# A change to a kernel

A Trainium2 kernel in raw Bass. Each change is traced through the code before it is run; then its result is given, and at the end why.

## The inputs

The reference program's inputs, by name, type and shape:

~~~text
L0_attn_a_x: float32 [4, 1024, 128]
L0_attn_a_Wqkv: float32 [128, 384]
L0_attn_a_bqkv: float32 [384]
L0_attn_a_Wout: float32 [128, 128]
L0_attn_a_bout: float32 [128]
L0_attn_b_Wqkv_w: float32 [384, 128]
L0_attn_b_Wqkv_b: float32 [384]
L0_attn_b_out_w: float32 [128, 128]
L0_attn_b_out_b: float32 [128]
L0_attn_b_distance_decay: float32 [1]
L0_ffn_norm_w: float32 [128]
L0_ffn_w_macro: float32 [4, 128]
L0_ffn_w_micro: float32 [4, 2, 128]
L0_ffn_w1: float32 [8, 256, 128]
L0_ffn_w2: float32 [8, 128, 256]
L1_attn_a_W_qkvb: float32 [3088, 128]
L1_attn_a_W_o: float32 [128, 1024]
L1_attn_a_ln_g: float32 [128]
L1_attn_a_ln_b: float32 [128]
L1_ffn_base_w: float32 [128, 128]
L1_ffn_base_b: float32 [128]
L1_ffn_lora_A: float32 [128, 8]
L1_ffn_lora_B: float32 [8, 8, 128]
L1_ffn_router_w: float32 [8, 128]
L1_ffn_router_b: float32 [8]
~~~

## The kernel

This version passes the check below. Parts that the changes do not touch are left out, as marked.

~~~python
import math
from contextlib import ExitStack
import concourse.bass as bass
from concourse import mybir
ALU = mybir.AluOpType
ACT = mybir.ActivationFunctionType
F32 = mybir.dt.float32
BF16 = mybir.dt.bfloat16
I32 = mybir.dt.int32
AX = mybir.AxisListType.X
P = 128
D = 128
BATCH, SEQ = 4, 1024
TOK = BATCH * SEQ
TILES = TOK // P
TPB = SEQ // P
# ... lines 17 to 19 left out
BANK = 512
class Kit:
    def __init__(self, nc, stack, shared=None):
        self.nc, self.stack = nc, stack
        self.shared = shared
    def sb(self, name, shape, dt=F32):
        return self.stack.enter_context(self.nc.sbuf_tensor(name, shape, dt))
    def ps(self, name, shape):
        return self.stack.enter_context(self.nc.psum_tensor(name, shape, F32))
    def sem(self, name):
        return self.nc.alloc_semaphore(name)
def counter(engine, sem, base=0):
    count = [0]
    def link(ins):
        count[0] += 1
        ins.then_inc(sem, 1)
        engine.wait_ge(sem, base + count[0])
    link.count = count
    return link
def over(ap, n):
    return ap.unsqueeze(len(ap.shape)).to_broadcast(list(ap.shape) + [n])
def over_mid(ap, n):
    return ap.unsqueeze(1).to_broadcast([ap.shape[0], n, ap.shape[1]])
def layer_norm(nc, tag, X, XN, XT, ident, gain=None, shift=None):
    GROUP = 8
    STEPS = TILES // GROUP
# ... lines 46 to 53 left out
        turned_ps = k.ps(f"{tag}_turned_ps", [P, 2, GROUP, P])
# ... lines 55 to 60 left out
        turned = k.sem(f"{tag}_turned")
        copied = k.sem(f"{tag}_copied")
        block = stack.enter_context(nc.Block())
# ... lines 64 to 101 left out
            def _(pe):
                for s in range(STEPS):
                    pe.wait_ge(normed, s + 1)
                    if s >= 2:
                        pe.wait_ge(copied, s - 1)
                    for t in range(GROUP):
                        last = pe.transpose(turned_ps[:, s % 2, t, :], XN[:, GROUP * s + t, :], ident)
                    last.then_inc(turned, 1)
# ... lines 110 to 118 left out
        kk = Kit(nc, stack)
# ... lines 120 to 128 left out
        v_ps = kk.ps(f"{tag}_v_ps", [P, 2, 4, D])
        projected = kk.sem(f"{tag}_projected")
# ... lines 131 to 137 left out
        v_out = kk.sem(f"{tag}_v_out")
        block = stack.enter_context(nc.Block())
        UNITS = 2 * CH
# ... lines 141 to 202 left out
        def _(sp):
            for u in range(UNITS):
                c, w = divmod(u, 2)
                sp.wait_ge(part3, u + 1)
                sp.dma_start(parts_dram[w].rearrange("s f t -> f s t")[:, :, c * CHUNK:(c + 1) * CHUNK],
                             parts[:, u % 2, :, :]).then_inc(stored[u % 2], 16)
            for b in range(2):
                sp.wait_ge(stored[b], 16 * CH)
# ... lines 211 to 224 left out
            def _(dve):
                link = counter(dve, step_done)
                link(dve.tensor_reduce(longest[:, :], longest2[:, :, :], AX, ALU.max))
                dve.tensor_tensor(square[:, :], longest[:, 0:1], longest[:, 1:2], ALU.mult).then_inc(square_done, 1)
                dve.wait_ge(row_done, 1)
                dve.tensor_reduce(top[:, :], row_ps[:, :], AX, ALU.max).then_inc(top_done, 1)
                dve.wait_ge(top_done, 1)
                dve.tensor_scalar(wide[:, :], top[:, :], SAFE_SCORE ** 2, None, ALU.is_gt)
            @block.tensor
            def _(pe):
                pe.wait_ge(square_done, 1)
                pe.matmul(row_ps[:, :], square[:, :], ident[0:HEADS, 0:HEADS], start=True, stop=True).then_inc(row_done, 1)
def attend(nc, tag, V, parts_dram, tables, op, out_all, ident):
    QT = TPB
    UNITS = QT * GH
# ... lines 240 to 247 left out
        table = tables["buffer"]
# ... lines 249 to 267 left out
        negated = k.sem(f"{tag}_negated")
        exped = k.sem(f"{tag}_exped")
        turned = k.sem(f"{tag}_turned")
# ... lines 271 to 277 left out
        block = stack.enter_context(nc.Block())
# ... lines 279 to 463 left out
    UNITS = JT * GH
    NG = (HEADS // GH) * BATCH
    SLOTS = 3
# ... lines 467 to 482 left out
        block = stack.enter_context(nc.Block())
# ... lines 484 to 621 left out
        inv = k.sb(f"{tag}_inv", [P, TILES, HEADS])
        t_ps = k.ps(f"{tag}_t_ps", [P, 4, NH, P])
        turned = k.sem(f"{tag}_turned")
        inverted = k.sem(f"{tag}_inverted")
        normed = k.sem(f"{tag}_normed")
        block = stack.enter_context(nc.Block())
        @block.tensor
        def _(pe):
            for t in range(TILES):
                b, qt = divmod(t, TPB)
                if t >= 4:
                    pe.wait_ge(normed, t - 3)
                for hg in range(NH):
                    last = pe.transpose(t_ps[:, t % 4, hg, :], out_t[:, hg * BATCH + b, qt * P:(qt + 1) * P], ident)
                last.then_inc(turned, 1)
        @block.vector
        def _(dve):
            for t in range(TILES):
                heads = t_ps[:, t % 4, :, :].rearrange("p g (h e) -> p (g h) e", e=VW)
                dve.wait_ge(turned, t + 1)
                dve.reciprocal(inv[:, t, :], heads[:, :, HD]).then_inc(inverted, 1)
                dve.wait_ge(inverted, t + 1)
                dve.tensor_tensor(out_all[:, t, :].rearrange("p (h e) -> p h e", e=HD), heads[:, :, 0:HD],
                                  over(inv[:, t, :], HD), ALU.mult).then_inc(normed, 1)
def project_out(nc, tag, out_all, w_out, b_out, X, ident):
    with ExitStack() as stack:
# ... lines 648 to 650 left out
        y_ps = k.ps(f"{tag}_y_ps", [P, 2, 4, D])
        turned = k.sem(f"{tag}_turned")
        copied = k.sem(f"{tag}_copied")
        projected = k.sem(f"{tag}_projected")
        biased = k.sem(f"{tag}_biased")
        added = k.sem(f"{tag}_added")
        block = stack.enter_context(nc.Block())
        STEPS = TILES // 4
        @block.tensor
        def _(pe):
            def turn(s):
                if s >= 2:
                    pe.wait_ge(copied, s - 1)
                for t in range(4):
                    last = pe.transpose(t_ps[:, s % 2, t, :], out_all[:, 4 * s + t, :], ident)
                last.then_inc(turned, 1)
            turn(0)
            for s in range(STEPS):
# ... lines 669 to 673 left out
                for t in range(4):
                    last = pe.matmul(y_ps[:, s % 2, t, :], out_t[:, s % 2, t, :], w_out, start=True, stop=True)
                last.then_inc(projected, 1)
        @block.scalar
        def _(act):
            for s in range(STEPS):
                act.wait_ge(turned, s + 1)
                if s >= 2:
                    act.wait_ge(projected, s - 1)
                act.copy(out_t[:, s % 2, :, :], t_ps[:, s % 2, :, :]).then_inc(copied, 1)
        @block.vector
        def _(dve):
            for s in range(STEPS):
                x = X[:, 4 * s:4 * s + 4, :]
                dve.tensor_tensor(x, x, over_mid(b_out, 4), ALU.add).then_inc(biased, 1)
                dve.wait_ge(projected, s + 1)
                dve.wait_ge(biased, s + 1)
                dve.tensor_tensor(x, x, y_ps[:, s % 2, :, :], ALU.add).then_inc(added, 1)
# ... lines 692 to 701 left out
        def _(pool):
            pool.iota(whole[:, :], pattern=[[1, WIN]], base=-(SEQ - P), channel_multiplier=-1).then_inc(counted, 1)
        @block.vector
        def _(dve):
            dve.wait_ge(counted, 1)
            dve.tensor_copy(distance[:, :], whole[:, :]).then_inc(made, 1)
        @block.scalar
        def _(act):
            act.wait_ge(made, 1)
            act.activation(distance[:, :], distance[:, :], ACT.Abs).then_inc(made, 1)
def attention_layer(nc, tag, X, w, ident, parts_dram, head_of, attend_all):
    with ExitStack() as stack:
        k = Kit(nc, stack)
        XN = k.sb(f"{tag}_XN", [P, TILES, D])
        V = k.sb(f"{tag}_V", [P, TILES, D])
        longest2 = k.sb(f"{tag}_longest2", [HEADS, 2, TOK // CHUNK])
        wide = k.sb(f"{tag}_wide", [1, 1], I32)
        with ExitStack() as inner:
            XT = Kit(nc, inner).sb(f"{tag}_XT", [P, TOK])
# ... lines 721 to 732 left out
def alibi_attention(nc, tag, X, w, ident, parts_dram, head_of):
    def attend_all(wide, V, out):
        with ExitStack() as stack:
# ... lines 736 to 743 left out
                def _(dve):
                    for h, s in enumerate(alibi_slopes()):
                        dve.memset(slopes[:, h:h + 1], -s)
# ... lines 747 to 751 left out
            def general():
                with ExitStack() as inner:
                    table = Kit(nc, inner).sb(f"{tag}_table", [P, GH, WIN])
# ... lines 755 to 758 left out
def decay_attention(nc, tag, X, w, ident, parts_dram, head_of):
    def attend_all(wide, V, out):
        with ExitStack() as stack:
            k2 = Kit(nc, stack)
            table = k2.sb(f"{tag}_table", [P, 1, WIN])
# ... lines 764 to 770 left out
                    def _(act):
                        act.activation(rate[:, :], w["decay"], ACT.Abs).then_inc(rate_set, 1)
                        act.wait_ge(rate_set, 1)
                        act.mul(rate[:, :], rate[:, :], -1.0).then_inc(rate_set, 1)
                        act.wait_ge(rate_set, 2)
                        act.activation(table[:, 0, :], table[:, 0, :], ACT.Exp, scale=rate[:, 0:1])
# ... lines 777 to 785 left out
def centred_attention(nc, tag, X, ident, parts_dram, shift_dram, head_of):
    with ExitStack() as stack:
        k = Kit(nc, stack)
        XN = k.sb(f"{tag}_XN", [P, TILES, D])
        with ExitStack() as inner:
            XT = Kit(nc, inner).sb(f"{tag}_XT", [P, TOK])
# ... lines 792 to 798 left out
            def _(dve):
                dve.tensor_tensor(X[:, :, :], X[:, :, :], XN[:, :, :], ALU.add)
# ... lines 801 to 823 left out
        block = stack.enter_context(nc.Block())
# ... lines 825 to 847 left out
        def _(pe):
            for n in range(TOK // BANK):
                pe.wait_ge(squared, n // (SEQ // BANK) + 1)
                pe.matmul(norm_ps[:, n * BANK:(n + 1) * BANK], head_of, squares[:, n * BANK:(n + 1) * BANK],
                          start=True, stop=True).then_inc(norm2_done, 1)
# ... lines 853 to 866 left out
        def _(sp):
            for b, c in enumerate(cut):
                sp.wait_ge(part3, b + 1)
                sp.dma_start(parts_dram[0].rearrange("s f t -> f s t")[:, :, c], parts[:, :, c]).then_inc(stored, 16)
            for b, c in enumerate(cut):
                sp.wait_ge(shift_done, b + 1)
                sp.dma_start(shift_dram[:, c], shift[:, c]).then_inc(stored, 16)
            sp.wait_ge(stored, 16 * 2 * BATCH)
# ... lines 875 to 879 left out
GATES = GROUPS + EXPERTS
# ... lines 881 to 883 left out
def route(nc, tag, Z, ZT, combine, w, ident):
    GROUP = 8
    STEPS = TILES // GROUP
    with ExitStack() as stack:
# ... lines 888 to 904 left out
        turned_ps = k.ps(f"{tag}_turned_ps", [P, 2, GROUP, P])
# ... lines 906 to 911 left out
        turned = k.sem(f"{tag}_turned")
        copied = k.sem(f"{tag}_copied")
# ... lines 914 to 916 left out
        block = stack.enter_context(nc.Block())
        cut = [slice(GROUP * s, GROUP * (s + 1)) for s in range(STEPS)]
        @block.scalar
        def _(act):
            for s, c in enumerate(cut):
                act.activation(scratch[:, c, :], Z[:, c, :], ACT.Square).then_inc(squared, 1)
            for s, c in enumerate(cut):
                act.wait_ge(ms_ready, s + 1)
                act.activation(std[:, c], ms[:, c], ACT.Sqrt, bias=eps[:, 0:1],
                               scale=1.0 / D).then_inc(std_ready, 1)
            for s in range(STEPS):
                act.wait_ge(turned, s + 1)
                act.activation(ZT[:, GROUP * P * s:GROUP * P * (s + 1)],
                               turned_ps[:, s % 2, :, :].rearrange("p t q -> p (t q)"), ACT.Copy,
                               scale=w["norm"]).then_inc(copied, 1)
# ... lines 932 to 934 left out
        def _(pe):
            for s in range(STEPS):
# ... lines 937 to 939 left out
                for t in range(GROUP):
                    last = pe.transpose(turned_ps[:, s % 2, t, :], scratch[:, GROUP * s + t, :], ident)
                last.then_inc(turned, 1)
            for s in range(STEPS):
                pe.wait_ge(copied, s + 1)
                for t in range(GROUP * s, GROUP * (s + 1)):
                    last = pe.matmul(gate_ps[:, t * GATES:(t + 1) * GATES], ZT[:, t * P:(t + 1) * P], w["gates"],
                                     start=True, stop=True)
            last.then_inc(gated, 1)
        @block.vector
        def _(dve):
            link = counter(dve, step_done)
            link(dve.memset(eps[:], RMS_EPS))
            for s, c in enumerate(cut):
                dve.wait_ge(squared, s + 1)
                dve.tensor_reduce(ms[:, c], scratch[:, c, :], AX, ALU.add).then_inc(ms_ready, 1)
            for s, c in enumerate(cut):
                dve.wait_ge(std_ready, s + 1)
                link(dve.reciprocal(rstd[:, c], std[:, c]))
                dve.tensor_tensor(scratch[:, c, :], Z[:, c, :], over(rstd[:, c], D), ALU.mult).then_inc(normed, 1)
# ... lines 960 to 967 left out
            dve.tensor_tensor(fine, fine, over(top[:, :, 1:], PER_GROUP), ALU.subtract).then_inc(shifted, 1)
# ... lines 969 to 994 left out
            link(dve.tensor_tensor(rank[:, :, :], rank[:, :, :], best[:, :, :], ALU.mult))
            link(dve.tensor_tensor(second[:, :, :], fine[:, :, :, 1], fine[:, :, :, 0], ALU.is_gt))
            out = combine[:, :, :].rearrange("p t (g e) -> p t g e", e=PER_GROUP)
            link(dve.tensor_tensor(out[:, :, :, 1], rank[:, :, :], second[:, :, :], ALU.mult))
            link(dve.tensor_tensor(out[:, :, :, 0], rank[:, :, :], out[:, :, :, 1], ALU.subtract))
def experts(nc, tag, Z, ZT, combine, w):
    CT = CHUNK // P
    UP_BANKS = 4
    with ExitStack() as stack:
        k = Kit(nc, stack)
        hidden = k.sb(f"{tag}_hidden", [P, FT, CHUNK])
        weighted = k.sb(f"{tag}_weighted", [P, EXPERTS, D])
        mixed = k.sb(f"{tag}_mixed", [P, D])
        up_ps = k.ps(f"{tag}_up_ps", [P, UP_BANKS, BANK])
        down_ps = k.ps(f"{tag}_down_ps", [P, 2, EXPERTS, D])
# ... lines 1010 to 1015 left out
        block = stack.enter_context(nc.Block())
        @block.tensor
        def _(pe):
            with pe.Fori(0, TOK // CHUNK) as c:
                for f in range(FT):
                    if f >= UP_BANKS:
                        pe.wait_ge(silu_done, c * FT + (f - UP_BANKS + 1))
                    pe.matmul(up_ps[:, f % UP_BANKS, :], w["w1"][:, f * P:(f + 1) * P],
                              ZT[:, bass.ds(c * CHUNK, CHUNK)], start=True, stop=True).then_inc(up_done, 1)
                pe.wait_ge(silu_done, c * FT + FT)
                for t in range(CT):
                    pe.wait_ge(down_out, c * CT + (t + 1))
                    for e in range(EXPERTS):
                        for h in range(HALVES):
                            last = pe.matmul(down_ps[:, t % 2, e, :],
# ... lines 1031 to 1033 left out
                    last.then_inc(down_done, 1)
        @block.scalar
        def _(act):
            with act.Fori(0, TOK // CHUNK) as c:
                for f in range(FT):
                    act.wait_ge(up_done, c * FT + (f + 1))
                    act.activation(hidden[:, f, :], up_ps[:, f % UP_BANKS, :], ACT.Silu).then_inc(silu_done, 1)
        @block.vector
        def _(dve):
            dve.sem_inc(down_out, 2)
            with dve.Fori(0, TOK // CHUNK) as c:
                for t in range(CT):
                    n = c * CT + t
                    dve.wait_ge(down_done, n + 1)
                    gate = combine[:, bass.ds(n, 1), :].rearrange("p o e -> p (o e)")
                    dve.tensor_tensor(weighted[:, :, :], down_ps[:, t % 2, :, :], over(gate, D),
                                      ALU.mult).then_inc(down_out, 1)
                    dve.wait_ge(down_out, n + 3)
                    dve.tensor_reduce(mixed[:, :], weighted[:, :, :].rearrange("p e d -> p d e"), AX,
                                      ALU.add).then_inc(summed, 1)
                    dve.wait_ge(summed, n + 1)
                    z = Z[:, bass.ds(n, 1), :].rearrange("p o d -> p (o d)")
                    dve.tensor_tensor(z, z, mixed[:, :], ALU.add).then_inc(z_added, 1)
                    dve.wait_ge(z_added, n + 1)
def moe_ffn(nc, tag, X, w, ident):
    with ExitStack() as stack:
        k = Kit(nc, stack)
        Z = k.sb(f"{tag}_Z", [P, TILES, D])
        ZT = k.sb(f"{tag}_ZT", [P, TOK])
        combine = k.sb(f"{tag}_combine", [P, TILES, EXPERTS])
        layer_norm(nc, f"{tag}_ln", X, Z, None, ident)
        for loop in range(LOOPS):
            route(nc, f"{tag}_route{loop}", Z, ZT, combine, w, ident)
            experts(nc, f"{tag}_experts{loop}", Z, ZT, combine, w)
        with nc.Block() as block:
            @block.vector
            def _(dve):
                dve.tensor_tensor(X[:, :, :], X[:, :, :], Z[:, :, :], ALU.add)
STEPS = BATCH
FH, FD = 16, 64
FW = FH * FD
def fast_weights(nc, tag, X, w, ident):
    with ExitStack() as stack:
        k = Kit(nc, stack)
# ... lines 1078 to 1257 stand in the diff
    with ExitStack() as stack:
        k = Kit(nc, stack)
        XN = k.sb(f"{tag}_XN", [P, TILES, D])
        XT = k.sb(f"{tag}_XT", [P, TOK])
        layer_norm(nc, f"{tag}_ln", X, XN, XT, ident)
        small = k.sb(f"{tag}_small", [P, TILES, LE + LR])
        top = k.sb(f"{tag}_top", [P, TILES])
        gates = k.sb(f"{tag}_gates", [P, TILES, LE], BF16)
        outer = k.sb(f"{tag}_outer", [P, TILES, LE * LR])
        outer_t = k.sb(f"{tag}_outer_t", [LE * LR, 2, 4, P])
        small_ps = k.ps(f"{tag}_small_ps", [P, TILES, LE + LR])
        t_ps = k.ps(f"{tag}_t_ps", [LE * LR, 2, 4, P])
        y_ps = k.ps(f"{tag}_y_ps", [P, 2, 4, D])
        small_done = k.sem(f"{tag}_small_done")
        step_done = k.sem(f"{tag}_step_done")
        shifted = k.sem(f"{tag}_shifted")
        exped = k.sem(f"{tag}_exped")
        outer_done = k.sem(f"{tag}_outer_done")
        turned = k.sem(f"{tag}_turned")
        copied = k.sem(f"{tag}_copied")
        projected = k.sem(f"{tag}_projected")
        added = k.sem(f"{tag}_added")
        block = stack.enter_context(nc.Block())
        LSTEPS = TILES // 4
        @block.tensor
        def _(pe):
            for t in range(TILES):
                last = pe.matmul(small_ps[:, t, :], XT[:, t * P:(t + 1) * P], w["lora"][:, D:D + LE + LR],
                                 start=True, stop=True)
            last.then_inc(small_done, 1)
            def turn(s):
                if s >= 2:
                    pe.wait_ge(copied, s - 1)
                for t in range(4):
                    last = pe.transpose(t_ps[:, s % 2, t, :], outer[:, 4 * s + t, :], ident)
                last.then_inc(turned, 1)
            pe.wait_ge(outer_done, 1)
            turn(0)
            for s in range(LSTEPS):
                if s + 1 < LSTEPS:
                    turn(s + 1)
                pe.wait_ge(copied, s + 1)
                if s >= 2:
                    pe.wait_ge(added, s - 1)
                for t in range(4):
                    tile = 4 * s + t
                    pe.matmul(y_ps[:, s % 2, t, :], XT[:, tile * P:(tile + 1) * P], w["lora"][:, 0:D],
                              start=True, stop=False)
                    last = pe.matmul(y_ps[:, s % 2, t, :], outer_t[:, s % 2, t, :], w["lora_b"],
                                     start=False, stop=True)
                last.then_inc(projected, 1)
        @block.scalar
        def _(act):
            act.wait_ge(shifted, 1)
            act.activation(small[:, :, 0:LE], small[:, :, 0:LE], ACT.Exp).then_inc(exped, 1)
            for s in range(LSTEPS):
                act.wait_ge(turned, s + 1)
                if s >= 2:
                    act.wait_ge(projected, s - 1)
                act.copy(outer_t[:, s % 2, :, :], t_ps[:, s % 2, :, :]).then_inc(copied, 1)
        @block.vector
        def _(dve):
            link = counter(dve, step_done)
            dve.wait_ge(small_done, 1)
            logits, mid = small[:, :, 0:LE], small[:, :, LE:]
            link(dve.tensor_tensor(logits, small_ps[:, :, 0:LE], over_mid(w["router_b"], TILES), ALU.add))
            link(dve.tensor_scalar(mid, small_ps[:, :, LE:], LORA_SCALE, None, ALU.mult))
            link(dve.tensor_reduce(top[:, :], logits, AX, ALU.max))
            dve.tensor_tensor(logits, logits, over(top[:, :], LE), ALU.subtract).then_inc(shifted, 1)
            dve.wait_ge(exped, 1)
            link(dve.tensor_reduce(top[:, :], logits, AX, ALU.add))
            link(dve.reciprocal(top[:, :], top[:, :]))
            link(dve.tensor_tensor(gates[:, :, :], logits, over(top[:, :], LE), ALU.mult))
            dve.tensor_tensor(outer[:, :, :].rearrange("p t (e r) -> p t e r", r=LR), over(gates[:, :, :], LR),
                              mid.unsqueeze(2).to_broadcast([P, TILES, LE, LR]), ALU.mult).then_inc(outer_done, 1)
            for s in range(LSTEPS):
                x = X[:, 4 * s:4 * s + 4, :]
                link(dve.tensor_tensor(x, x, over_mid(w["base_b"], 4), ALU.add))
                dve.wait_ge(projected, s + 1)
                dve.tensor_tensor(x, x, y_ps[:, s % 2, :, :], ALU.add).then_inc(added, 1)
WEIGHTS = {
    "a": {"qkv": [P, 3 * D], "out": [P, D], "b_qk": [P, 2], "b_v": [D], "b_out": [D]},
# ... lines 1340 to 1344 left out
def load(nc, tag, k, dram, names):
# ... lines 1346 to 1349 left out
    with nc.Block() as block:
        @block.sync
        def _(sp):
            for n, shape in names.items():
                src = dram[f"{tag[0]}_{n}"]
                if len(shape) == 1:
                    src = src.partition_broadcast(P)
                dst = tiles[n][:, :, :] if len(shape) == 3 else tiles[n][:, :]
                sp.dma_start(dst, src).then_inc(loaded, 16)
            sp.wait_ge(loaded, 16 * len(names))
    return {n: (t[:, :, :] if len(names[n]) == 3 else t[:, :]) for n, t in tiles.items()}
def build(nc, t, out, stages=8, first=0):
    with ExitStack() as stack:
        k = Kit(nc, stack)
        X = k.sb("X", [P, TILES, D])
        ident = k.sb("ident", [P, P])
        parts_dram = nc.dram_tensor("qk_parts", [2, 3, D, TOK], BF16, kind="Internal").ap()
# ... lines 1367 to 1372 left out
            def _(sp):
                sp.dma_start(X[:, :, :], x_dram).then_inc(read, 16)
                sp.wait_ge(read, 16)
            @block.gpsimd
            def _(pool):
                pool.memset(ident[:, :], 0.0).then_inc(ident_set, 1)
                pool.wait_ge(ident_set, 1)
                pool.affine_select(out=ident[:, :], in_=ident[:, :], compare_op=ALU.not_equal, fill=1.0,
                                   base=0, pattern=[[-1, P]], channel_multiplier=1).then_inc(ident_set, 1)
# ... lines 1382 to 1403 left out
                        def _(dve):
                            dve.memset(before[:, :, :], 0.0).then_inc(zeroed, 1)
                            dve.wait_ge(zeroed, 1)
                            for g in range(1, GROUPS):
                                dve.memset(before[:, g, 0:g], 1.0)
# ... lines 1409 to 1424 left out
            def _(sp):
                sp.dma_start(out.rearrange("b (t p) d -> p (b t) d", p=P), X[:, :, :]).then_inc(written, 16)
                sp.wait_ge(written, 16)
def layout(i):
# ... lines 1429 to 1445 left out
    heads = np.asarray(i["L1_attn_a_W_qkvb"]).reshape(FH, 3 * FD + 1, D)
# ... lines 1447 to 1455 left out
def kernel(**inputs):
# ... lines 1457 to 1461 left out
    dram = {n: nc.dram_tensor(f"in_{n}", a.shape, mybir.dt.from_np(a.dtype), kind="ExternalInput").ap()
# ... lines 1463 to 1467 left out
~~~

## The check

Each version is built for the chip and then run in the instruction-level simulator with its race detector on. The run must end, and the outputs must be finite and agree with the reference within bounds. A version can fail by a data race, a semaphore race, a deadlock, NaN or inf, wrong values, a read of memory that it has not written, or a refusal by the build. The simulator fills memory that was never written with NaN and refuses most reads of bytes that still belong to an earlier tile. The race detector takes semaphore waits and drains, with what follows from them, as order. Queue order serves between TensorE's matmuls and transposes, except in the row-tile case below; on another engine it does not order a compute instruction's write after an earlier compute instruction's read, whatever the distance. It also counts as data races, when nothing orders them, two engines on one PSUM bank and 32-partition quadrant, reads included; two matmuls from different row tiles of one tiling mode into one bank and quadrant; and two Pool instructions in which different Q7 cores both read or both write the same 16 partitions, the cores being counted from each operand's start partition. A wait on an engine's compute instruction covers its earlier compute instructions. Most reads of SBUF or PSUM bytes last written under another tensor's name are refused, padding included.

## Change 1, to the kernel above

~~~diff
--- before.py
+++ after.py
@@ -1078,180 +1078,330 @@
         H = k.sb(f"{tag}_H", [P, TILES, D])
         HT = k.sb(f"{tag}_HT", [P, TOK])
         layer_norm(nc, f"{tag}_ln", X, H, HT, ident)
-        with ExitStack() as inner:
-            recur(nc, f"{tag}_recur", Kit(nc, inner), H, HT, w, ident)
+        recur(nc, f"{tag}_recur", H, HT[:, :], w, ident)
         layer_norm(nc, f"{tag}_ln2", H, H, None, ident, gain=w["ln_g"], shift=w["ln_b"])
         with nc.Block() as block:
             @block.vector
             def _(dve):
                 dve.tensor_tensor(X[:, :, :], X[:, :, :], H[:, :, :], ALU.add)
-def recur(nc, tag, k, H, HT, w, ident):
-    BT = TPB
-    ht = k.sb(f"{tag}_ht", [P, STEPS, P])
-    q = k.sb(f"{tag}_q", [P, STEPS, FW])
-    key = k.sb(f"{tag}_k", [P, STEPS, FW])
-    v = k.sb(f"{tag}_v", [P, STEPS, FW])
-    low = k.sb(f"{tag}_low", [P, 2, FW])
-    prod = k.sb(f"{tag}_prod", [P, STEPS, FW])
-    mixed = k.sb(f"{tag}_mixed", [P, 2, FW])
-    mixed_t = k.sb(f"{tag}_mixed_t", [P, FW // P, P])
-    inv_q = k.sb(f"{tag}_inv_q", [P, STEPS, FH])
-    inv_k = k.sb(f"{tag}_inv_k", [P, STEPS, FH])
-    beta = k.sb(f"{tag}_beta", [P, STEPS, FH])
-    kk = k.sb(f"{tag}_kk", [P, STEPS, STEPS, FH])
-    kq = k.sb(f"{tag}_kq", [P, STEPS, STEPS, FH])
-    lower = k.sb(f"{tag}_lower", [P, STEPS, STEPS, FH])
-    coef = k.sb(f"{tag}_coef", [P, STEPS, STEPS, FH])
-    term = k.sb(f"{tag}_term", [P, STEPS, FH])
-    qkv_ps = k.ps(f"{tag}_qkv_ps", [P, 2, FW])
-    beta_ps = k.ps(f"{tag}_beta_ps", [P, BANK])
-    turned_ps = k.ps(f"{tag}_turned_ps", [P, FW // P, P])
-    y_ps = k.ps(f"{tag}_y_ps", [P, BANK])
-    ht_set = k.sem(f"{tag}_ht_set")
-    projected = k.sem(f"{tag}_projected")
-    beta_done = k.sem(f"{tag}_beta_done")
-    beta_exp = k.sem(f"{tag}_beta_exp")
-    low_done = k.sem(f"{tag}_low_done")
-    chain = k.sem(f"{tag}_chain")
-    qk_out = k.sem(f"{tag}_qk_out")
-    v_out = k.sem(f"{tag}_v_out")
-    act_step = k.sem(f"{tag}_act_step")
-    mixed_done = k.sem(f"{tag}_mixed_done")
-    turned = k.sem(f"{tag}_turned")
-    copied = k.sem(f"{tag}_copied")
-    attended = k.sem(f"{tag}_attended")
-    added = k.sem(f"{tag}_added")
-    block = k.stack.enter_context(nc.Block())
-    UNITS = 3 * STEPS
-    @block.gpsimd
-    def _(pool):
-        with pool.Fori(0, BT) as bt:
-            pool.wait_ge(projected, bt * UNITS)
-            pool.wait_ge(beta_done, bt)
-            for s in range(STEPS):
-                pool.tensor_copy(ht[:, s, :], HT[:, bass.ds(bt * P + s * SEQ, P)]).then_inc(ht_set, 1)
-    @block.tensor
-    def _(pe):
-        with pe.Fori(0, BT) as bt:
-            pe.wait_ge(ht_set, bt * STEPS + STEPS)
-            for u in range(UNITS):
-                kind, s = divmod(u, STEPS)
-                pe.wait_ge(qk_out, bt * (2 * STEPS) + min(2 * STEPS, max(u - 1, 0)))
-                if u > 2 * STEPS + 1:
-                    pe.wait_ge(v_out, bt * STEPS + (u - 1 - 2 * STEPS))
-                if u < 2:
-                    pe.wait_ge(v_out, bt * STEPS)
+def recur(nc, tag, H, HT, w, ident):
+    with ExitStack() as stack:
+        k = Kit(nc, stack)
+        kk = k.sb(f"{tag}_kk", [P, STEPS, STEPS, TPB, FH])
+        kq = k.sb(f"{tag}_kq", [P, STEPS, STEPS, TPB, FH])
+        sums = k.sb(f"{tag}_sums", [P, 2, STEPS, TPB, FH])
+        dots(nc, f"{tag}_dots", HT, w, kk, kq, sums)
+        combine_values(nc, f"{tag}_values", H, HT, w, kk, kq, sums, ident)
+def heads(ap):
+    return ap.rearrange("p s (h e) -> p s h e", e=FD)
+def one(ap):
+    return ap.rearrange("p s o h -> p s (o h)")
+def stage_tokens(act, HT, ht, b):
+    src = HT.rearrange("p (s t) -> p s t", s=STEPS)[:, :, bass.ds(b * P, P)]
+    return act.copy(ht, src)
+def dots(nc, tag, HT, w, kk, kq, sums):
+    PAIR = 2 * STEPS
+    SLOTS = 4
+    ORDER = (("kk", 1), ("kk", 2), ("kq", 0), ("kq", 1), ("kq", 2), ("kq", 3))
+    with ExitStack() as stack:
+        k = Kit(nc, stack)
+        ht = k.sb(f"{tag}_ht", [P, 2, STEPS, P])
+        vecs = k.sb(f"{tag}_vecs", [P, 2, PAIR, FW])
+        low = k.sb(f"{tag}_low", [P, 2, FW])
+        prod = k.sb(f"{tag}_prod", [P, 2, STEPS, FW])
+        prod3 = k.sb(f"{tag}_prod3", [P, STEPS - 1, FW])
+        vec_ps = k.ps(f"{tag}_vec_ps", [P, SLOTS, FW])
+        ht_set = k.sem(f"{tag}_ht_set")
+        projected = k.sem(f"{tag}_projected")
+        negated = k.sem(f"{tag}_negated")
+        low_done = k.sem(f"{tag}_low_done")
+        vec_out = k.sem(f"{tag}_vec_out")
+        prod_done = k.sem(f"{tag}_prod_done")
+        reduced = k.sem(f"{tag}_reduced")
+        prod3_done = k.sem(f"{tag}_prod3_done")
+        block = stack.enter_context(nc.Block())
+        @block.tensor
+        def _(pe):
+            with pe.Fori(0, TPB // 2) as i:
+                for half in range(2):
+                    b = i * 2 + half
+                    pe.wait_ge(ht_set, b + 1)
+                    for u in range(PAIR):
+                        pe.wait_ge(vec_out, b * PAIR + (u + 1))
+                        at = (FW if u < STEPS else 0) + 0
+                        for c in range(FW // BANK):
+                            last = pe.matmul(vec_ps[:, u % SLOTS, c * BANK:(c + 1) * BANK],
+                                             ht[:, half, u % STEPS, :],
+                                             w["qkv"][:, at + c * BANK:at + (c + 1) * BANK],
+                                             start=True, stop=True)
+                        last.then_inc(projected, 1)
+        @block.scalar
+        def _(act):
+            def tile(b, half, last):
+                if not last:
+                    stage_tokens(act, HT, ht[:, 1 - half, :, :], b + 1).then_inc(ht_set, 1)
+                for u in range(PAIR):
+                    n = b * PAIR + (u + 1)
+                    act.wait_ge(projected, n)
+                    act.wait_ge(vec_out, n + 2)
+                    act.activation(low[:, u % 2, :], vec_ps[:, u % SLOTS, :], ACT.Relu,
+                                   scale=-1.0).then_inc(negated, 1)
+                    act.wait_ge(negated, n)
+                    act.activation(low[:, u % 2, :], low[:, u % 2, :], ACT.Exp,
+                                   scale=-1.0).then_inc(low_done, 1)
+            stage_tokens(act, HT, ht[:, 0, :, :], 0).then_inc(ht_set, 1)
+            tile(0, 0, False)
+            with act.Fori(0, TPB // 2 - 1) as i:
+                tile(i * 2 + 1, 1, False)
+                tile(i * 2 + 2, 0, False)
+            tile(TPB - 1, 1, True)
+        @block.gpsimd
+        def _(pool):
+            with pool.Fori(0, TPB // 2) as i:
+                for half in range(2):
+                    b = i * 2 + half
+                    for m, (kind, t) in enumerate(ORDER):
+                        other = t if kind == "kk" else STEPS + t
+                        n = t if kind == "kk" else t + 1
+                        pool.wait_ge(vec_out, b * PAIR + (other + 1 + SLOTS))
+                        pool.wait_ge(reduced, b * len(ORDER) + (m + 1))
+                        pool.tensor_tensor(prod[:, m % 2, 0:n, :], vecs[:, half, 0:n, :],
+                                           vecs[:, half, other:other + 1, :].to_broadcast([P, n, FW]),
+                                           ALU.mult).then_inc(prod_done, 1)
+        @block.vector
+        def _(dve):
+            dve.sem_inc(vec_out, SLOTS)
+            dve.sem_inc(reduced, 2)
+            def take(b, half, u):
+                dve.wait_ge(low_done, b * PAIR + (u + 1))
+                dve.scalar_tensor_tensor(out=vecs[:, half, u, :], in0=vec_ps[:, u % SLOTS, :], scalar=0.0,
+                                         in1=low[:, u % 2, :], op0=ALU.max, op1=ALU.add).then_inc(vec_out, 1)
+            def reduce(b, m):
+                kind, t = ORDER[m]
+                n = t if kind == "kk" else t + 1
+                dve.wait_ge(prod_done, b * len(ORDER) + (m + 1))
+                dst = (kk if kind == "kk" else kq)[:, t, 0:n, bass.ds(b, 1), :]
+                dve.tensor_reduce(one(dst), heads(prod[:, m % 2, 0:n, :]), AX, ALU.add).then_inc(reduced, 1)
+            def last_keys(b, half):
+                n = STEPS - 1
+                dve.tensor_tensor(prod3[:, :, :], vecs[:, half, 0:n, :],
+                                  vecs[:, half, n:n + 1, :].to_broadcast([P, n, FW]), ALU.mult).then_inc(prod3_done, 1)
+                for which in range(2):
+                    dve.tensor_reduce(one(sums[:, which, :, bass.ds(b, 1), :]),
+                                      heads(vecs[:, half, which * STEPS:(which + 1) * STEPS, :]), AX, ALU.add)
+                dve.wait_ge(prod3_done, b + 1)
+                dve.tensor_reduce(one(kk[:, n, 0:n, bass.ds(b, 1), :]), heads(prod3[:, :, :]), AX, ALU.add)
+            def tile(b, half):
+                for u in range(PAIR):
+                    take(b, half, u)
+                    if u == 0:
+                        dve.wait_ge(vec_out, b * PAIR + SLOTS)
+                        last_keys(b - 1, 1 - half)
+                    elif u <= len(ORDER):
+                        reduce(b - 1, u - 1)
+            for u in range(PAIR):
+                take(0, 0, u)
+            with dve.Fori(0, TPB // 2 - 1) as i:
+                tile(i * 2 + 1, 1)
+                tile(i * 2 + 2, 0)
+            tile(TPB - 1, 1)
+            dve.wait_ge(vec_out, TPB * PAIR + SLOTS)
+            last_keys(TPB - 1, 1)
+            for m in range(len(ORDER)):
+                reduce(TPB - 1, m)
+def combine_values(nc, tag, H, HT, w, kk, kq, sums, ident):
+    with ExitStack() as stack:
+        k = Kit(nc, stack)
+        ht = k.sb(f"{tag}_ht", [P, 2, STEPS, P])
+        v = k.sb(f"{tag}_v", [P, 2, STEPS, FW])
+        prod1 = k.sb(f"{tag}_prod1", [P, 2, 2, FW])
+        prod2 = k.sb(f"{tag}_prod2", [P, 2, 3, FW])
+        prod3 = k.sb(f"{tag}_prod3", [P, 4, FW])
+        mixed = k.sb(f"{tag}_mixed", [P, 2, FW])
+        mixed_t = k.sb(f"{tag}_mixed_t", [P, 2, FW // P, P])
+        beta = k.sb(f"{tag}_beta", [P, STEPS, TPB, FH])
+        lower = mixed[:, :, :].rearrange("p a (t r b h) -> p (a t) r b h", t=2, r=STEPS, b=TPB)
+        coef = k.sb(f"{tag}_coef", [P, STEPS, STEPS, TPB, FH])
+        term = k.sb(f"{tag}_term", [P, STEPS, TPB, FH])
+        v_ps = k.ps(f"{tag}_v_ps", [P, 2, FW])
+        turned_ps = k.ps(f"{tag}_turned_ps", [P, FW // P, P])
+        y_ps = k.ps(f"{tag}_y_ps", [P, 2, BANK])
+        beta_ps = y_ps[:, 1, :].rearrange("p (t h) -> p t h", h=FH)
+        beta_done = k.sem(f"{tag}_beta_done")
+        beta_exp = k.sem(f"{tag}_beta_exp")
+        chain = k.sem(f"{tag}_chain")
+        coef_done = k.sem(f"{tag}_coef_done")
+        ht_set = k.sem(f"{tag}_ht_set")
+        projected = k.sem(f"{tag}_projected")
+        v_out = k.sem(f"{tag}_v_out")
+        scaled = k.sem(f"{tag}_scaled")
+        scaled3 = k.sem(f"{tag}_scaled3")
+        summing = k.sem(f"{tag}_summing")
+        mixed_done = k.sem(f"{tag}_mixed_done")
+        turned = k.sem(f"{tag}_turned")
+        copied = k.sem(f"{tag}_copied")
+        attended = k.sem(f"{tag}_attended")
+        added = k.sem(f"{tag}_added")
+        block = stack.enter_context(nc.Block())
+        @block.tensor
+        def _(pe):
+            pe.sem_inc(turned, 2)
+            pe.sem_inc(attended, 2)
+            def project(b, half, s):
+                pe.wait_ge(v_out, b * STEPS + (s + 1))
                 for c in range(FW // BANK):
-                    at = kind * FW + c * BANK
-                    last = pe.matmul(qkv_ps[:, u % 2, c * BANK:(c + 1) * BANK], ht[:, s, :],
+                    at = 2 * FW + c * BANK
+                    last = pe.matmul(v_ps[:, s % 2, c * BANK:(c + 1) * BANK], ht[:, half, s, :],
                                      w["qkv"][:, at:at + BANK], start=True, stop=True)
                 last.then_inc(projected, 1)
-            for s in range(STEPS):
-                last = pe.matmul(beta_ps[:, s * FH:(s + 1) * FH], ht[:, s, :], w["qkv"][:, 3 * FW:3 * FW + FH],
+            def tile(b, half, final):
+                if not final:
+                    pe.wait_ge(ht_set, b + 2)
+                for t in range(STEPS):
+                    n = b * STEPS + (t + 1)
+                    pe.wait_ge(mixed_done, n + STEPS)
+                    pe.wait_ge(copied, n)
+                    for c in range(FW // P):
+                        last = pe.transpose(turned_ps[:, c, :], mixed[:, t % 2, c * P:(c + 1) * P], ident)
+                    last.then_inc(turned, 1)
+                    if not final:
+                        project(b + 1, 1 - half, t)
+                    pe.wait_ge(copied, n + 1)
+                    pe.wait_ge(added, n)
+                    for c in range(FW // P):
+                        last = pe.matmul(y_ps[:, t % 2, 0:D], mixed_t[:, t % 2, c, :], w["out"][:, c, :],
+                                         start=(c == 0), stop=(c == FW // P - 1))
+                    last.then_inc(attended, 1)
+            for t in range(TILES):
+                last = pe.matmul(beta_ps[:, t, :], HT[:, t * P:(t + 1) * P], w["qkv"][:, 3 * FW:3 * FW + FH],
                                  start=True, stop=True)
             last.then_inc(beta_done, 1)
+            pe.wait_ge(ht_set, 1)
+            for s in range(STEPS):
+                project(0, 0, s)
+            with pe.Fori(0, TPB // 2 - 1) as i:
+                tile(i * 2, 0, False)
+                tile(i * 2 + 1, 1, False)
+            tile(TPB - 2, 0, False)
+            tile(TPB - 1, 1, True)
+        @block.scalar
+        def _(act):
+            act.sem_inc(v_out, 2)
+            act.sem_inc(copied, 1)
+            def take_value(b, half, s):
+                act.wait_ge(projected, b * STEPS + (s + 1))
+                act.copy(v[:, half, s, :], v_ps[:, s % 2, :]).then_inc(v_out, 1)
+            def tile(b, half, final):
+                if not final:
+                    stage_tokens(act, HT, ht[:, 1 - half, :, :], b + 1).then_inc(ht_set, 1)
+                for t in range(STEPS):
+                    n = b * STEPS + (t + 1)
+                    act.wait_ge(turned, n + 2)
+                    act.wait_ge(attended, n)
+                    act.copy(mixed_t[:, t % 2, :, :], turned_ps[:, :, :]).then_inc(copied, 1)
+                    if not final:
+                        if t == 0:
+                            act.wait_ge(mixed_done, b * STEPS + STEPS)
+                        take_value(b + 1, 1 - half, t)
+            act.wait_ge(beta_done, 1)
+            act.activation(beta[:, :, :, :].rearrange("p s b h -> p (s b) h"), beta_ps[:, :, :], ACT.Exp,
+                           scale=-1.0).then_inc(beta_exp, 1)
+            stage_tokens(act, HT, ht[:, 0, :, :], 0).then_inc(ht_set, 1)
+            for s in range(STEPS):
+                take_value(0, 0, s)
+            with act.Fori(0, TPB // 2 - 1) as i:
+                tile(i * 2, 0, False)
+                tile(i * 2 + 1, 1, False)
+            tile(TPB - 2, 0, False)
+            tile(TPB - 1, 1, True)
+        def of_tile(b, t, n):
+            return over(one(coef[:, t, 0:n, bass.ds(b, 1), :]), FD)
+        @block.gpsimd
+        def _(pool):
+            pool.wait_ge(coef_done, 1)
+            with pool.Fori(0, TPB // 2) as i:
+                for half in range(2):
+                    b = i * 2 + half
+                    for t, prod in ((1, prod1), (2, prod2)):
+                        pool.wait_ge(v_out, b * STEPS + (t + 3))
+                        pool.tensor_tensor(heads(prod[:, half, :, :]), heads(v[:, half, 0:t + 1, :]),
+                                           of_tile(b, t, t + 1), ALU.mult).then_inc(scaled, 1)
+        @block.vector
+        def _(dve):
+            dve.sem_inc(mixed_done, STEPS)
+            dve.sem_inc(added, 2)
+            link = counter(dve, chain)
+            link(dve.reciprocal(sums[:, :, :, :, :], sums[:, :, :, :, :]))
+            inv_k, inv_q = sums[:, 0, :, :, :], sums[:, 1, :, :, :]
+            link(dve.tensor_scalar(inv_q, inv_q, FD ** -0.5, None, ALU.mult))
             for t in range(STEPS):
-                pe.wait_ge(mixed_done, bt * STEPS + (t + 1))
-                pe.wait_ge(copied, bt * STEPS + t)
-                for c in range(FW // P):
-                    last = pe.transpose(turned_ps[:, c, :], mixed[:, t % 2, c * P:(c + 1) * P], ident)
-                last.then_inc(turned, 1)
-                pe.wait_ge(copied, bt * STEPS + (t + 1))
-                pe.wait_ge(added, bt * STEPS + t)
-                for c in range(FW // P):
-                    last = pe.matmul(y_ps[:, 0:D], mixed_t[:, c, :], w["out"][:, c, :], start=(c == 0),
-                                     stop=(c == FW // P - 1))
-                last.then_inc(attended, 1)
-    @block.scalar
-    def _(act):
-        with act.Fori(0, BT) as bt:
-            for u in range(UNITS):
-                kind, s = divmod(u, STEPS)
-                act.wait_ge(projected, bt * UNITS + (u + 1))
-                if kind == 2:
-                    act.copy(v[:, s, :], qkv_ps[:, u % 2, :]).then_inc(v_out, 1)
-                    continue
-                act.wait_ge(qk_out, bt * (2 * STEPS) + max(u - 1, 0))
-                act.activation(low[:, u % 2, :], qkv_ps[:, u % 2, :], ACT.Relu, scale=-1.0).then_inc(act_step, 1)
-                act.wait_ge(act_step, bt * (2 * STEPS) + (u + 1))
-                act.activation(low[:, u % 2, :], low[:, u % 2, :], ACT.Exp, scale=-1.0).then_inc(low_done, 1)
-            act.wait_ge(beta_done, bt + 1)
-            act.activation(beta[:, :, :], beta_ps[:, 0:STEPS * FH].rearrange("p (s h) -> p s h", h=FH), ACT.Exp,
-                           scale=-1.0).then_inc(beta_exp, 1)
+                for table, inv, n in ((kk, inv_k, t), (kq, inv_q, t + 1)):
+                    if n:
+                        row = table[:, t, 0:n, :, :]
+                        link(dve.tensor_tensor(row, row, inv_k[:, 0:n, :, :], ALU.mult))
+                        link(dve.tensor_tensor(row, row, inv[:, t:t + 1, :, :].to_broadcast([P, n, TPB, FH]), ALU.mult))
+            dve.wait_ge(beta_exp, 1)
+            link(dve.tensor_scalar(beta[:, :, :, :], beta[:, :, :, :], 1.0, None, ALU.add))
+            link(dve.reciprocal(beta[:, :, :, :], beta[:, :, :, :]))
+            def by(table, t, s):
+                return table[:, t, s:s + 1, :, :].to_broadcast([P, s + 1, TPB, FH])
             for t in range(STEPS):
-                act.wait_ge(turned, bt * STEPS + (t + 1))
-                act.wait_ge(attended, bt * STEPS + t)
-                act.copy(mixed_t[:, :, :], turned_ps[:, :, :]).then_inc(copied, 1)
-    def heads(ap):
-        return ap.rearrange("p s (h e) -> p s h e", e=FD)
-    @block.vector
-    def _(dve):
-        LINKS = 79
-        with dve.Fori(0, BT) as bt:
-            link = counter(dve, chain, bt * LINKS)
-            for u in range(2 * STEPS):
-                kind, s = divmod(u, STEPS)
-                dve.wait_ge(low_done, bt * (2 * STEPS) + (u + 1))
-                dve.scalar_tensor_tensor(out=(q, key)[kind][:, s, :], in0=qkv_ps[:, u % 2, :], scalar=0.0,
-                                         in1=low[:, u % 2, :], op0=ALU.max, op1=ALU.add).then_inc(qk_out, 1)
-            dve.wait_ge(qk_out, bt * (2 * STEPS) + 2 * STEPS)
-            for src, inv in ((q, inv_q), (key, inv_k)):
-                link(dve.tensor_reduce(inv[:, :, :], heads(src[:, :, :]), AX, ALU.add))
-                link(dve.reciprocal(inv[:, :, :], inv[:, :, :]))
-            link(dve.tensor_scalar(inv_q[:, :, :], inv_q[:, :, :], FD ** -0.5, None, ALU.mult))
-            dve.wait_ge(beta_exp, bt + 1)
-            link(dve.tensor_scalar(beta[:, :, :], beta[:, :, :], 1.0, None, ALU.add))
-            link(dve.reciprocal(beta[:, :, :], beta[:, :, :]))
-            for t in range(STEPS):
-                for dots, other, inv, n in ((kk, key, inv_k, t), (kq, q, inv_q, t + 1)):
-                    if n == 0:
-                        continue
-                    link(dve.tensor_tensor(prod[:, 0:n, :], key[:, 0:n, :],
-                                           other[:, t:t + 1, :].to_broadcast([P, n, FW]), ALU.mult))
-                    link(dve.tensor_reduce(dots[:, t, 0:n, :], heads(prod[:, 0:n, :]), AX, ALU.add))
-                    link(dve.tensor_tensor(dots[:, t, 0:n, :], dots[:, t, 0:n, :], inv_k[:, 0:n, :], ALU.mult))
-                    link(dve.tensor_tensor(dots[:, t, 0:n, :], dots[:, t, 0:n, :],
-                                           inv[:, t:t + 1, :].to_broadcast([P, n, FH]), ALU.mult))
-            for t in range(STEPS):
-                link(dve.tensor_copy(lower[:, t, t, :], beta[:, t, :]))
+                link(dve.tensor_copy(lower[:, t, t, :, :], beta[:, t, :, :]))
+                if t:
+                    link(dve.memset(lower[:, t, 0:t, :, :], 0.0))
                 for s in range(t):
-                    n = s + 1
-                    by = kk[:, t, s:s + 1, :].to_broadcast([P, n, FH])
-                    if s == 0:
-                        link(dve.memset(lower[:, t, 0:t, :], 0.0))
-                    link(dve.tensor_tensor(term[:, 0:n, :], lower[:, s, 0:n, :], by, ALU.mult))
-                    link(dve.tensor_tensor(lower[:, t, 0:n, :], lower[:, t, 0:n, :], term[:, 0:n, :],
-                                           ALU.subtract))
+                    link(dve.tensor_tensor(term[:, 0:s + 1, :, :], lower[:, s, 0:s + 1, :, :], by(kk, t, s), ALU.mult))
+                    link(dve.tensor_tensor(lower[:, t, 0:s + 1, :, :], lower[:, t, 0:s + 1, :, :],
+                                           term[:, 0:s + 1, :, :], ALU.subtract))
                 if t:
-                    link(dve.tensor_tensor(lower[:, t, 0:t, :], lower[:, t, 0:t, :],
-                                           beta[:, t:t + 1, :].to_broadcast([P, t, FH]), ALU.mult))
+                    link(dve.tensor_tensor(lower[:, t, 0:t, :, :], lower[:, t, 0:t, :, :],
+                                           beta[:, t:t + 1, :, :].to_broadcast([P, t, TPB, FH]), ALU.mult))
             for t in range(STEPS):
                 for s in range(t, -1, -1):
-                    n = s + 1
-                    by = kq[:, t, s:s + 1, :].to_broadcast([P, n, FH])
-                    if s == t:
-                        link(dve.tensor_tensor(coef[:, t, 0:n, :], lower[:, s, 0:n, :], by, ALU.mult))
-                    else:
-                        link(dve.tensor_tensor(term[:, 0:n, :], lower[:, s, 0:n, :], by, ALU.mult))
-                        link(dve.tensor_tensor(coef[:, t, 0:n, :], coef[:, t, 0:n, :], term[:, 0:n, :], ALU.add))
-                n = t + 1
-                if t == 0:
-                    dve.wait_ge(v_out, bt * STEPS + STEPS)
-                dve.wait_ge(turned, bt * STEPS + max(t - 1, 0))
-                by = over(coef[:, t, 0:n, :], FD)
-                dst = mixed[:, t % 2:t % 2 + 1, :] if t == 0 else prod[:, 0:n, :]
-                scaled = dve.tensor_tensor(heads(dst), heads(v[:, 0:n, :]), by, ALU.mult)
-                for r in range(1, n):
-                    link(scaled)
-                    a = prod[:, 0, :] if r == 1 else mixed[:, t % 2, :]
-                    scaled = dve.tensor_tensor(mixed[:, t % 2, :], a, prod[:, r, :], ALU.add)
-                scaled.then_inc(mixed_done, 1)
-                dve.wait_ge(mixed_done, bt * STEPS + (t + 1))
-            for t in range(STEPS):
-                dve.wait_ge(attended, bt * STEPS + (t + 1))
-                h = H[:, bass.ds(bt + t * BT, 1), :].rearrange("p o d -> p (o d)")
-                dve.tensor_tensor(h, h, y_ps[:, 0:D], ALU.add).then_inc(added, 1)
-            assert link.count[0] == LINKS, link.count[0]
+                    dst = coef[:, t, 0:s + 1, :, :] if s == t else term[:, 0:s + 1, :, :]
+                    link(dve.tensor_tensor(dst, lower[:, s, 0:s + 1, :, :], by(kq, t, s), ALU.mult))
+                    if s < t:
+                        link(dve.tensor_tensor(coef[:, t, 0:s + 1, :, :], coef[:, t, 0:s + 1, :, :],
+                                               term[:, 0:s + 1, :, :], ALU.add))
+            dve.sem_inc(coef_done, 1)
+            def add_output(b, t):
+                dve.wait_ge(attended, b * STEPS + (t + 3))
+                h = H[:, bass.ds(t * TPB + b, 1), :].rearrange("p o d -> p (o d)")
+                dve.tensor_tensor(h, h, y_ps[:, t % 2, 0:D], ALU.add).then_inc(added, 1)
+            def tile(b, half, first):
+                def room(t):
+                    dve.wait_ge(turned, b * STEPS + (t + 1))
+                dve.wait_ge(v_out, b * STEPS + 3)
+                room(0)
+                dve.tensor_tensor(heads(mixed[:, 0:1, :]), heads(v[:, half, 0:1, :]), of_tile(b, 0, 1),
+                                  ALU.mult).then_inc(mixed_done, 1)
+                if not first:
+                    add_output(b - 1, STEPS - 1)
+                dve.wait_ge(v_out, b * STEPS + (STEPS + 2))
+                dve.tensor_tensor(heads(prod3[:, :, :]), heads(v[:, half, :, :]), of_tile(b, 3, 4),
+                                  ALU.mult).then_inc(scaled3, 1)
+                dve.wait_ge(scaled, b * 2 + 1)
+                room(1)
+                dve.tensor_tensor(mixed[:, 1, :], prod1[:, half, 0, :], prod1[:, half, 1, :], ALU.add).then_inc(mixed_done, 1)
+                add_output(b, 0)
+                dve.wait_ge(scaled3, b + 1)
+                dve.tensor_tensor(prod3[:, 0:2, :], prod3[:, 0:2, :], prod3[:, 2:4, :], ALU.add).then_inc(summing, 1)
+                dve.wait_ge(scaled, b * 2 + 2)
+                dve.tensor_tensor(prod2[:, half, 0, :], prod2[:, half, 0, :], prod2[:, half, 1, :], ALU.add).then_inc(summing, 1)
+                dve.wait_ge(summing, b * 2 + 2)
+                room(2)
+                dve.tensor_tensor(mixed[:, 0, :], prod2[:, half, 0, :], prod2[:, half, 2, :], ALU.add).then_inc(mixed_done, 1)
+                add_output(b, 1)
+                room(3)
+                dve.tensor_tensor(mixed[:, 1, :], prod3[:, 0, :], prod3[:, 1, :], ALU.add).then_inc(mixed_done, 1)
+                add_output(b, 2)
+            dve.wait_ge(coef_done, 1)
+            tile(0, 0, True)
+            with dve.Fori(0, TPB // 2 - 1) as i:
+                tile(i * 2 + 1, 1, False)
+                tile(i * 2 + 2, 0, False)
+            tile(TPB - 1, 1, False)
+            add_output(TPB - 1, STEPS - 1)
 LE, LR = 8, 8
 LORA_SCALE = 16 / LR
 def lora_ffn(nc, tag, X, w, ident):
~~~

### Trace

1. Hunks in order.
- `fast_weights`: drops the inner Kit and calls `recur` with `HT[:, :]`.
- Old `recur` removed, with its 79-link DVE chain and Fori waits.
- New `recur`: `kk`, `kq`, `sums`, then two blocks.
- `dots`: PE projects keys, then queries, into 4 slots of `vec_ps`; ACT makes `low`; DVE fills `vecs` and reduces; Pool multiplies.
- `combine_values`: `v_ps` 2 slots, `turned_ps`, `y_ps` with `beta_ps` inside it, `lower` inside `mixed`, 15 semaphores.

2. PSUM. `vec_ps` is 4 x 1024 x 4 = 16384 bytes, all 8 banks, two per slot. Second block: `v_ps` 8192 + `turned_ps` 4096 + `y_ps` 4096 = 16384. `beta_ps` is 32 x 16 = 512 floats, exactly bank 1 of `y_ps`. Each fits.

3. SBUF. X, H, HT 49152; ident 512; kk 8192, kq 8192, sums 4096: 70144. `dots`: ht 4096 + vecs 65536 + low 8192 + prod 32768 + prod3 12288 = 122880. `combine_values`: 4096 + 32768 + 16384 + 24576 + 16384 + 8192 + 8192 + 2048 + 8192 + 2048 = 122880, the same. With qkv 3088 x 4 = 12352, out 4096 and two broadcast vectors 1024, the total is 210496. By the Trainium skill's SBUF page about 208 KiB = 212992 is usable. That leaves about 2,300 bytes. Other resident tensors stand in left-out lines, so this is tight but not shown to overflow.

4. `dots`, PE against DVE. PE waits `vec_out >= b*8+u+1`, with 4 given by `sem_inc`. u=0..3 of tile 0 pass at once; u=4 needs 5, one take, freeing slot 0. At b=3, u=0 it needs 25, so 21 takes, the last being tile 2 u=4, also slot 0. ACT's Relu reads that slot before the take, which waits `low_done`. Closed.

5. `low`. ACT waits `vec_out >= n+2`: n=3 (u=2) needs 5, so take 0 has finished with `low` slot 0. Exp waits `negated >= n`. Closed.

6. `ht` in `dots`. ACT writes `ht[1-half]` for b+1 at the start of tile b, after `projected >= 8b`, so PE has finished tile b-1 there. PE waits `ht_set >= b+1`. The last stage call is for b+1 = 7, columns 896 to 1023 of each step: in bounds.

7. Pool. m=0 (kk,1) needs `vec_out >= 8b+6`: takes 0 and 1. m=5 (kq,3) needs 8b+12: all eight. `reduced >= 6b+m+1` with 2 given means 6b+m-1 reductions, exactly the one that freed `prod[m%2]`. Does this deadlock? `reduce(b-1,5)` at u=6 of tile b needs Pool's last product of b-1, which needs only takes of b-1 and earlier reductions. No cycle.

8. Can `take(b,half,0)` overwrite `vecs` while DVE's unsignalled `sums` reductions of tile b-2 still read it? Those sit in tile b-1 at u=0, and `prod3_done` does not cover them. The take waits `low_done >= 8b+1`; ACT got there through `vec_out >= 8b+3`, which is 8b-1 takes, up to take (b-1,6), later on DVE than the reductions. A wait on an engine's compute instruction covers its earlier compute instructions, so this is ordered. Pool's reads of b-2 ended before `reduce(b-2,5)` in tile b-1.

9. `prod3` in `dots`: rewritten after `vec_out >= 8b+4`, all takes of tile b-1, which follow the previous reduction on the queue. For the last tile the wait is 68. Closed, and those takes are also the RAW order for `last_keys`.

10. Is every table entry read also written? kk[t,s] for s<t: t=1,2 by Pool and `reduce`, t=3 by `last_keys`. kq[t,s] for s<=t by m=2..5. The normalising rows use 0:n only; `by` reads s<t or s<=t. `sums[0]` is keys (u 0..3, columns at FW), `sums[1]` queries. `lower[t,0:t]` gets a memset, the diagonal a copy. The recurrence matches the removed arithmetic, widened by TPB.

11. `lower` aliases `mixed`: 2 x 2 x 4 x 8 x 16 = 2048 elements, the (a t) strides 1024 and 512 merge. Both are one tensor, so no foreign name is read. Every link waits, so coefficients are finished before `sem_inc(coef_done,1)` and before `mixed` is written.

12. `beta_ps`. 32 matmuls of 16 columns, each a group of its own. The first output matmul into bank 1 (t=1) waits `copied >= 3`, two ACT copies, both after ACT's beta Exp. Bank collision with ACT is excluded.

13. Values. `project(b+1,..,t)` waits `v_out >= 4(b+1)+t+1`, with 2 given: the copy two back, same `v_ps` slot. ACT writes `v[1-half]` after `mixed_done >= 4b+4`, i.e. all mixed results of tile b-1 (4 given). DVE had waited `scaled` for that tile, so Pool's reads are over as well.

14. Pool `prod1`/`prod2`: written at b after `v_out >= 4b+4` and 4b+5; the v copy for b lies behind `mixed_done >= 4b`, tile b-2 finished. So DVE's reads of `prod1[half]` and `prod2[half]` are over.

15. DVE `prod3` in values: does its write at b follow the read for t=3 of b-1? `add_output(b-1,3)` comes first and waits `attended >= 4b+2`, 4b real ones; PE's matmul for it followed that `mixed_done`. Ordered. `scaled3 >= b+1`, then `summing >= 2b+2`, cover both in-place adds.

16. `mixed`: `room(t)` waits `turned >= 4b+t+1`, 2 given, so the transpose two back is done. `y_ps`: `added >= n`, 2 given, same pattern. `turned_ps`: `copied >= n`, 1 given. `mixed_t`: ACT's `attended >= n`. For b=0,t=2: 3 turned, 3 attended and 3 added, each one real, all attainable.

17. Cycle test at the tile edge: DVE mixed(b,0) needs v copy (b,0), made in ACT's tile b-1. PE tile b needs `ht_set >= b+2`, ACT's first act of tile b. DVE's `add_output(b,0)` needs PE t=0, whose projection waits only on older copies. The last tile passes `final=True`, with no projections or stages unmatched; `add_output(7,3)` waits 34 = 32+2. Terminates.

18. Legality. Pool touches SBUF only. DVE sources have one PSUM operand at most. Broadcasts have at most three free dims. The full `sums` reciprocal has four contiguous dims that merge; the Trainium skill does not say whether the builder merges them. The nine added semaphores count against the 256 on the core, of which some are reserved; the total cannot be formed.

19. Forecast: no order or value fault was found. The riskiest access is the rewrite of `vecs` over the unsignalled reductions, closed by `act.wait_ge(vec_out, n + 2)`. The remaining risk is a build refusal over space, semaphores or dims.

Verdict before the run: it passes the check (chance of passing: 80 in 100).

### Result

The version passed the check.

## Why change 1 passed

A near version failed with a data race:

~~~text
PsumBankConflict: PSUM bank conflict (core 0): PE WRITE(f_recur_values_y_ps) and the earlier DVE READ(f_recur_values_y_ps) both use PSUM bank 7, partitions 0-31, and nothing orders them: the earlier instruction is DVE instruction #2251 and engine PE is only synchronized with DVE instructions through #2250.
Prior Instruction I-17351 : DVE TensorTensor wait:S[f_recur_values_attended]>=3 out=[dt.float32@f_H_set:[[4096, 128], [1, 128]]] in=[dt.float32@f_H_set:[[4096, 128], [1, 128]], dt.float32@f_recur_values_y_ps_set:[[256, 128], [1, 128]]] op=AluOpType.add  update:S[f_recur_values_added]++1
[cut]
~~~

From that version to this one:

~~~diff
--- before.py
+++ after.py
@@ -1224,8 +1224,8 @@
         coef = k.sb(f"{tag}_coef", [P, STEPS, STEPS, TPB, FH])
         term = k.sb(f"{tag}_term", [P, STEPS, TPB, FH])
-        beta_ps = k.ps(f"{tag}_beta_ps", [P, TILES, FH])
         v_ps = k.ps(f"{tag}_v_ps", [P, 2, FW])
         turned_ps = k.ps(f"{tag}_turned_ps", [P, FW // P, P])
-        y_ps = k.ps(f"{tag}_y_ps", [P, 2, D])
+        y_ps = k.ps(f"{tag}_y_ps", [P, 2, BANK])
+        beta_ps = y_ps[:, 1, :].rearrange("p (t h) -> p t h", h=FH)
         beta_done = k.sem(f"{tag}_beta_done")
         beta_exp = k.sem(f"{tag}_beta_exp")
@@ -1270,5 +1270,5 @@
                     pe.wait_ge(added, n)
                     for c in range(FW // P):
-                        last = pe.matmul(y_ps[:, t % 2, :], mixed_t[:, t % 2, c, :], w["out"][:, c, :],
+                        last = pe.matmul(y_ps[:, t % 2, 0:D], mixed_t[:, t % 2, c, :], w["out"][:, c, :],
                                          start=(c == 0), stop=(c == FW // P - 1))
                     last.then_inc(attended, 1)
@@ -1368,5 +1368,5 @@
                 dve.wait_ge(attended, b * STEPS + (t + 3))
                 h = H[:, bass.ds(t * TPB + b, 1), :].rearrange("p o d -> p (o d)")
-                dve.tensor_tensor(h, h, y_ps[:, t % 2, :], ALU.add).then_inc(added, 1)
+                dve.tensor_tensor(h, h, y_ps[:, t % 2, 0:D], ALU.add).then_inc(added, 1)
             def tile(b, half, first):
                 def room(t):
~~~

The easiest place to break was the output accumulator. PE fills slot `t % 2` while DVE may still add the other slot into `H`. `pe.wait_ge(added, n)` with `dve.sem_inc(added, 2)` orders PE only behind the add two back: for b=0, t=1 it asks for 2, which is all given in advance. So the two slots must lie in different banks. `y_ps = k.ps(f"{tag}_y_ps", [P, 2, BANK])` does that, at 2048 bytes per slot.

In the near version `[P, 2, D]` put both 512-byte slots in one bank. Its message names the DVE add waiting for `attended` >= 3, which is `add_output(0, 0)`, and a PE write to `y_ps` in bank 7. That PE write is likely the t=1 matmul. The columns were disjoint, but the deciding rule, stated by the check and by the Trainium skill's PSUM page, counts bank and quadrant.

With two banks, slot 0 is next written at t=2. That waits for `added` >= 3, one real add. Moving `beta_ps` into slot 1 makes room within the eight banks, and its ACT read is over before t=1's matmul, which waits for `copied` >= 3.

On a chip. No chip run of this version is shown, and a pass in the simulator leaves that open.

The trace in hindsight. The forecast was right. Steps 2 and 16 together carry the deciding place: bank 1 is the second slot of `y_ps`, and `added >= n` with 2 given protects only the same slot. Neither step says that adjacent slots overlap in time and so need separate banks, and step 19 ranks the `vecs` rewrite as riskiest instead.

Step 9 is false in "all takes of tile b-1, which follow the previous reduction on the queue": `take(b, half, 0)` comes before `last_keys`, so seven of the eight follow; the wait for 8b+4 still covers the reduction.

Steps 3 and 18 left space, semaphore count and merged dims open because of left-out lines or builder behaviour. The pass settles these for the build.

To carry over. When a PSUM result is double-buffered and its semaphore is pre-credited by the number of slots, check that each slot fills its own bank, since the wait leaves neighbouring slots unordered between the writing and the reading engine.
